# A change to a kernel

A Trainium2 kernel in raw Bass. Each change is traced through the code before it is run; then its result is given, and at the end why.

## The inputs

From the reference program:

~~~python
kernel_name = 'mk_vit_tower_d1_tok_img4096_r4_139fcb'
~~~

The reference program's inputs, by name, type and shape:

~~~text
x: float32 [16, 128, 64, 2]
L0_tok_log_dt: float32 [128]
L0_tok_B: float32 [128, 64, 2]
L0_tok_inv_A_real: float32 [128, 64]
L0_tok_A_imag: float32 [128, 64]
L0_attn_wq: float32 [1024, 1024]
L0_attn_wk: float32 [1024, 1024]
L0_attn_wv: float32 [1024, 1024]
L0_attn_wo: float32 [1024, 1024]
L0_ffn_qweight_t: int8 [1024, 1024]
L0_ffn_wscale: float32 [1024]
L0_ffn_bias: float32 [1024]
~~~

## The kernel

This version passes the check below. Parts that the changes do not touch are left out, as marked.

~~~python
from contextlib import ExitStack
import concourse.bass as bass
from concourse import mybir
F32 = mybir.dt.float32
F16 = mybir.dt.float16
BF16 = mybir.dt.bfloat16
I32 = mybir.dt.int32
I8 = mybir.dt.int8
ALU = mybir.AluOpType
ACT = mybir.ActivationFunctionType
AX_X = mybir.AxisListType.X
P = 128
# ... lines 13 to 41 left out
def vit_block(nc, x, log_dt, B, inv_A_real, A_imag, wq, wk, wv, wo, w8, wscale, bias, consts, out):
    NB, H, L = out.shape
# ... lines 44 to 47 left out
    HC = 8
    NCH = H // HC
    NS = P // NA
    assert (NB * NA, H, HEADS * HD, tuple(x.shape)) == (P, P, L, (2, P, H, NB))
    V, K, Q, O = range(4)
# ... lines 53 to 56 left out
    with ExitStack() as ctx:
        def sb(name, shape, dt=F32, c=ctx):
            return c.enter_context(nc.sbuf_tensor(name, shape, dt))
        def sem(name):
            return ctx.enter_context(nc.semaphore(name))
        def sems(name):
            return [sem(f"{name}0"), sem(f"{name}1")]
# ... lines 64 to 70 left out
        def both(halves, r):
            return halves.rearrange("p (f r n) -> p f r n", f=2, r=2)[:, :, r]
        def split(rows_):
            return rows_.rearrange("p (f n) -> p f n", f=2)
# ... lines 75 to 85 left out
        consts_in = sem("consts_in")
        wt = sb("wt", [P, 4, NA, 2, 2, HALF], F16)
        wf = sb("wf", [P, NA, L], BF16)
        kl = sb("kl", [P, L])
        xs = sb("xs", [P, 2, L], F16)
        xt = sb("xt", [P, 2, 2, 4, P], F16)
        vh = sb("vh", [P, HEADS, HD + 1], F16)
        vl = sb("vl", [P, HEADS, HD], F16)
        pj = ctx.enter_context(nc.psum_tensor("pj", [P, 2, HALF], F32))
        AHEAD = 2
        blocks = wt[:].rearrange("p m k f r n -> p (m k) (f r n)").bitcast(F32)
        mats = [wv, wk, wq, wo]
        w_in = [sem(f"w_in{j}") for j in range(4 * NA)]
        abs_rdy, abs_summed = sem("abs_rdy"), sem("abs_summed")
        scale_rdy, chain_w = sem("scale_rdy"), sem("chain_w")
        tile_scaled, tile_high, tile_low = sem("tile_scaled"), sem("tile_high"), sem("tile_low")
# ... lines 102 to 108 stand in the diff
        def part_of(space, start, *dims):
            size = 1
            for d in dims:
                size *= d
            t = space[:, start:start + size]
            names = "abcd"[:len(dims)]
            if len(dims) > 1:
                t = t.rearrange(f"p ({' '.join(names)}) -> p {' '.join(names)}", **{c: d for c, d in zip(names[1:], dims[1:])})
            return t, start + size
        def staged(j):
            return blocks[:, j + AHEAD]
        SUM_ORDER = (V, O, K, Q)
        def scales_before(m):
            return SUM_ORDER.index(m)
        def power(dve, chain, allmx, ms):
            chain(dve.tensor_scalar(allmx, allmx, 1e-30, None, ALU.max))
            chain(dve.tensor_scalar(allmx.bitcast(I32), allmx.bitcast(I32), 0x7F800000, None, ALU.bitwise_and))
            chain(dve.reciprocal(wscl[:, ms], allmx))
            chain(dve.tensor_scalar(unscale[:, ms], allmx, 1.0 / W_TOP, None, ALU.mult))
            dve.tensor_scalar(wscl[:, ms], wscl[:, ms], W_TOP, None, ALU.mult).then_inc(scale_rdy, 1)
        def scaled_tile(j):
            return wscl[:, j // NA:j // NA + 1], wt[:, j // NA, j % NA]
        NEXT_LAST, LAST_ROWS = NCH - 2, NCH - 1
        def values_bank(n, hf):
            return ops[:, hf].rearrange("p k t -> p (k t)") if n == LAST_ROWS else pj[:, hf]
        def load_rows(sp, n, rows_):
            for parity in k_stored:
                sp.wait_ge(parity, 16 * (n + 1))
            if n == 0:
                sp.wait_ge(abs_rdy, 2 * NA)
# ... lines 139 to 146 stand in the diff
            if n == LAST_ROWS:
# ... lines 148 to 154 stand in the diff
                    else:
                        sp.wait_ge(v_full, 2 * n)
                sp.dma_start_transpose(turned[:, f].rearrange("p r k t -> p (r k) t"), hs_(halves, f, L)).then_inc(rows_turned[f], 16)
        def store_rows(sp, n, halves):
            sp.wait_ge(x_low, n + 1)
            sp.dma_start(x_dram.rearrange("h c n -> (h c) n")[P * n:P * n + P], halves).then_inc(x_stored, 16)
        def store_values(sp, n):
            sp.wait_ge(v_high, 2 * (n + 1))
            sp.wait_ge(v_low, 2 * (n + 1))
            sp.dma_start(vh_dram.rearrange("h c n -> (h c) n")[P * n:P * n + P], vh[:].rearrange("p j d -> p (j d)")).then_inc(v_stored, 16)
            sp.dma_start(vl_dram.rearrange("h c n -> (h c) n")[P * n:P * n + P], vl[:].rearrange("p j d -> p (j d)")).then_inc(v_stored, 16)
        def half_statistics(dve, n, which, src, hf):
            last = dve.bn_stats(st[:, which, 6 * hf:6 * hf + 6], hs_(src, hf))
            if hf:
                last.then_inc((sum1, sum2)[which], 1)
                dve.wait_ge((sum1, sum2)[which], n + 1)
                dve.bn_aggr(st[:, which, 12:14], st[:, which, 0:12]).then_inc(stats_rdy[which], 1)
        def normed(dve, n, which, dst, src):
# ... lines 173 to 179 stand in the diff
            normed(dve, n, 0, rows_, rows_).then_inc(x_rdy, 1)
        roots = [0]
        def inverse_root(pool, n, which):
            pool.wait_ge(stats_rdy[which], n + 1)
            variance, root, half, poly = (st[:, which, c:c + 1] for c in (13, 16, 17, 18))
            shrink, top = ((minus_xhalf, x3halves), (minus_half, three_halves))[which]
            todo = ((variance, variance, eps, ALU.add), (root, variance, minus_half, ALU.pow),
                    (half, variance, shrink, ALU.mult), (poly, root, root, ALU.mult),
                    (poly, poly, half, ALU.mult), (poly, poly, top, ALU.add))
            for step in todo:
                pool.tensor_tensor(*step).then_inc(pch, 1)
                roots[0] += 1
                pool.wait_ge(pch, roots[0])
            pool.tensor_tensor(st[:, which, 19:20], root, poly, ALU.mult).then_inc(root_rdy[which], 1)
        def rows_high(act, n, rows_, halves):
            act.wait_ge(x_rdy, n + 1)
            if n == 0:
                act.wait_ge(abs_rdy, 2 * NA)
            elif n != LAST_ROWS:
                act.wait_ge(x_stored, 16 * n)
                for half in rows_turned:
                    act.wait_ge(half, 16 * n)
            act.activation(both(halves, 0), split(rows_), ACT.Copy).then_inc(x_high, 1)
        def rows_low(pool, n, rows_, halves):
            pool.wait_ge(x_high, n + 1)
            pool.tensor_tensor(both(halves, 1), split(rows_), both(halves, 0), ALU.subtract).then_inc(x_low, 1)
        def values_high(act, n, hf):
            act.wait_ge(v_full, 2 * n + hf + 1)
            need(act, v_stored, 32 * n)
            act.activation(vh[:, 16 * hf:16 * hf + 16, 0:HD], values_bank(n, hf).rearrange("p (j d) -> p j d", d=HD), ACT.Copy,
                           scale=V_SHIFT / X_SCALE).then_inc(v_high, 1)
        def values_low(dve, n, hf):
            dve.wait_ge(v_high, 2 * n + hf + 1)
            hh = slice(16 * hf, 16 * hf + 16)
            dve.scalar_tensor_tensor(out=vl[:, hh], in0=values_bank(n, hf).rearrange("p (j d) -> p j d", d=HD), scalar=V_SHIFT / X_SCALE,
                                     in1=vh[:, hh, 0:HD], op0=ALU.mult, op1=ALU.subtract).then_inc(v_low, 1)
# ... lines 216 to 222 left out
        def values(pe, n, turned, hf, ks=range(NA)):
# ... lines 224 to 233 left out
            return product(pe, V, hf, values_bank(n, hf), lambda k: turned[:, k // 4, 0, k % 4], lambda k: turned[:, k // 4, 1, k % 4], v_full, ks)
        def values_in_parts(pe, n, turned):
            for part in range(2):
                for hf in range(2):
                    last = values(pe, n, turned, hf, range(4 * part, 4 * part + 4))
                if part == 0:
                    last.then_inc(v_half, 1)
        xs_rows = xs[:].rearrange("p r n -> p (r n)")
        with ExitStack() as s12:
            def tb(name, shape, dt=F32):
                return s12.enter_context(nc.sbuf_tensor(name, shape, dt))
            PARTS = 4
            HP, CP = H // PARTS, NCH // PARTS
            GP = HC // 4
            U, W, PT, RT = range(4)
            xq = tb("xq", [P, 2, 2, 2 * HC, NB])
# ... lines 250 to 256 left out
            fa = tb("fa", [P, 2, HC, NB, NA])
            wide = wf[:].rearrange("p k n -> p (k n)").bitcast(F32)
            rest = blocks[:, O * NA + AHEAD:(O + 1) * NA].rearrange("p j n -> p (j n)")
            mags, at = part_of(wide, 0, 2, HC, NA, NS)
            mags2, at = part_of(wide, at, 2, HC, NA, NS)
            fb, at = part_of(rest, 0, 2, HC, NB, NA)
# ... lines 263 to 272 left out
            out_stages = [kl[:], xs[:].rearrange("p r n -> p (r n)").bitcast(F32), xt[:].rearrange("p f r k t -> p (f r k t)").bitcast(F32),
# ... lines 274 to 278 left out
            k_full, k_taken = sem("k_full"), sem("k_taken")
            out_in = w_in[O * NA:]
            params_in, ones_rdy = sem("params_in"), sem("ones_rdy")
            x_in = sems("x_in")
            chain_s = sem("chain_s")
            turn_rdy, small_rdy, small_sin, plain_rdy = sem("turn_rdy"), sem("small_rdy"), sem("small_sin"), sem("plain_rdy")
            expo_rdy, frac_rdy = sem("expo_rdy"), sem("frac_rdy")
            z0_rdy, zp_rdy, zr_rdy, z8_rdy = sem("z0_rdy"), sem("zp_rdy"), sem("zr_rdy"), sem("z8_rdy")
            half_sin = sem("half_sin")
            sin0, sinp_rdy, sinr_rdy, sin8 = sem("sin0"), sem("sinp_rdy"), sem("sinr_rdy"), sem("sin8")
            tables_rdy, tab_rdy = sem("tables_rdy"), sem("tab_rdy")
            pq_rdy, rs_rdy, f1_rdy, sum_rdy = sem("pq_rdy"), sem("rs_rdy"), sem("f1_rdy"), sem("sum_rdy")
            def col(n):
                return wk1[:, n]
            dt, er, dec, theta, frac, f16, f128 = (col(n) for n in range(6, 13))
            ai, first_b, second_b = par[:, 2], par[:, 3], par[:, 4]
            def hs(q):
                return slice(q * HC, (q + 1) * HC)
            def hp(p):
                return slice(p * HP, (p + 1) * HP)
            def tab(kind, p=None):
                return tabs[:, kind] if p is None else tabs[:, kind, hp(p)]
            def over_entries(t, p, n):
                return t[:, hp(p)].unsqueeze(2).to_broadcast([P, HP, n])
            def counts(n):
# ... lines 304 to 315 stand in the diff
                return pj[:, 0] if m == O else ps_m[:]
            block = s12.enter_context(nc.Block(no_gpsimd_drain=True))
            @block.sync
            def _(sp):
                sp.dma_start(par[:, 0], log_dt).then_inc(params_in, 16)
                sp.dma_start(par[:, 1], inv_A_real).then_inc(params_in, 16)
                sp.dma_start(par[:, 2], A_imag).then_inc(params_in, 16)
                sp.dma_start(par[:, 3:5], B.rearrange("t p h -> p t h")).then_inc(params_in, 16)
                sp.dma_start(cst[:], consts).then_inc(consts_in, 16)
                def matrix(m):
                    for j in range(m * NA, (m + 1) * NA):
                        sp.dma_start(staged(j), mats[m][(j % NA) * P:(j % NA + 1) * P, :]).then_inc(w_in[j], 16)
                def out_tile(n):
                    if n >= STAGES:
                        sp.wait_ge(abs_rdy, NA + n - STAGES + 1)
                    sp.dma_start(out_stages[n % STAGES], wo[n * P:(n + 1) * P, :]).then_inc(out_in[n], 16)
                def x_pair(e):
                    if e >= 2:
                        sp.wait_ge(f1_rdy, 4 * (e - 1))
                    for part in range(2):
                        sp.dma_start(xq[:, e % 2, part], x[part][:, 2 * HC * e:2 * HC * (e + 1)]).then_inc(x_in[e % 2], 16)
                matrix(V)
                x_pair(0)
                for n in range(STAGES):
                    out_tile(n)
                matrix(K)
                x_pair(1)
                for n in range(STAGES, NA):
                    out_tile(n)
                matrix(Q)
# ... lines 346 to 361 stand in the diff
            def _(pool):
                n = [0]
                def chain(ins):
                    n[0] += 1
                    ins.then_inc(chain_s, 1)
                    pool.wait_ge(chain_s, n[0])
                def fraction(out_, scale_):
                    chain(pool.tensor_scalar(out_, frac, scale_, None, ALU.mult))
                    chain(pool.tensor_scalar(par[:, 0], out_, ROUND, None, ALU.add))
                    chain(pool.tensor_scalar(par[:, 0], par[:, 0], ROUND, None, ALU.subtract))
                    pool.tensor_tensor(out_, out_, par[:, 0], ALU.subtract).then_inc(frac_rdy, 1)
                pool.memset(ones[:], 1.0).then_inc(ones_rdy, 1)
                pool.memset(vh[:, :, HD:HD + 1], 1.0).then_inc(ones_set, 1)
                pool.wait_ge(consts_in, 16)
                pool.wait_ge(params_in, 64)
                chain(pool.tensor_scalar(first_b, first_b, column(C_SIGN2), None, ALU.mult))
                chain(pool.tensor_scalar(second_b, second_b, 2.0, None, ALU.mult))
                pool.wait_ge(turn_rdy, 2)
                fraction(f16, 16.0)
                pool.wait_ge(frac_rdy, 1)
                fraction(f128, 128.0)
                pool.wait_ge(frac_rdy, 2)
                chain(pool.tensor_tensor(par[:, 0], er, er, ALU.mult))
                chain(pool.tensor_tensor(par[:, 1], ai, ai, ALU.mult))
                pool.tensor_tensor(col(15), par[:, 0], par[:, 1], ALU.add).then_inc(plain_rdy, 1)
                def lows(js):
                    for j in js:
                        _, dst = scaled_tile(j)
                        pool.wait_ge(tile_high, j + 1)
# ... lines 391 to 400 stand in the diff
                n = [0]
                def chain(ins):
                    n[0] += 1
                    ins.then_inc(chain_w, 1)
                    dve.wait_ge(chain_w, n[0])
                def stt(out_, in0, scalar, in1, op0, op1):
                    return dve.scalar_tensor_tensor(out=out_, in0=in0, scalar=scalar, in1=in1, op0=op0, op1=op1)
                def tt(out_, in0, in1, op):
                    return dve.tensor_tensor(out_, in0, in1, op)
                def first_angles(p):
                    chain(tt(ya, over_entries(frac, p, NS), counts(NS), ALU.mult))
                    chain(dve.tensor_scalar(ta, ya, ROUND, None, ALU.add))
                    stt(ya, ta, ROUND, ya, ALU.subtract, ALU.subtract).then_inc(z0_rdy, 1)
                def second_angles(p):
                    chain(tt(y1, over_entries(f16, p, NA), counts(NA), ALU.mult))
# ... lines 416 to 491 left out
                def scale(m):
                    dve.wait_ge(abs_summed, (scales_before(m) + 1) * NA)
                    chain(dve.tensor_reduce(allmx[:, m:m + 1], sum_bank(m), AX_X, ALU.max))
                    power(dve, chain, allmx[:, m:m + 1], slice(m, m + 1))
# ... lines 496 to 500 left out
                chain(dve.tensor_scalar(col(0), theta, 1.0 / TWO_PI, ROUND, ALU.mult, ALU.add))
                chain(dve.tensor_scalar(col(0), col(0), ROUND, None, ALU.subtract))
                for part in (PI2_HI, PI2_MID, PI2_LO):
                    chain(stt(theta, col(0), -part, theta, ALU.mult, ALU.add))
                dve.tensor_scalar(frac, theta, 1.0 / TWO_PI, None, ALU.mult).then_inc(turn_rdy, 1)
                dve.wait_ge(turn_rdy, 2)
                dve.wait_ge(consts_in, 16)
                first_angles(0)
                chain(dve.tensor_scalar(col(4), frac, ROUND, None, ALU.add))
                stt(col(3), col(4), ROUND, frac, ALU.subtract, ALU.subtract).then_inc(small_rdy, 1)
                decay_step()
                dve.wait_ge(frac_rdy, 1)
                second_angles(0)
                dve.wait_ge(frac_rdy, 2)
                block_angles(0)
                coefficients()
# ... lines 517 to 526 stand in the diff
                    if q >= 2:
                        dve.wait_ge(k_full, (q - 1) * GP)
                    tq = ps_t[:, q % 2, 0:4 * HC * NA].rearrange("p (t h e) -> p t h e", t=4, e=NA)
# ... lines 530 to 537 stand in the diff
                            dve.wait_ge(rs_rdy, q + 1)
# ... lines 539 to 554 stand in the diff
                            first_angles(p + 1)
                            second_angles(p + 1)
                            block_angles(p + 1)
                        if q % CP == 1:
# ... lines 559 to 568 stand in the diff
                    for n in ns:
                        j = SUMMED_TILES[n]
                        if j // NA == O:
                            act.wait_ge(out_in[j % NA], 16)
                        else:
                            act.wait_ge(w_in[j], 16)
                        if n >= 2:
                            act.wait_ge(abs_summed, n - 1)
                        tile = out_stages[j % NA % STAGES] if j // NA == O else staged(j)
                        act.activation(ring[:, n % 2], tile, ACT.Abs).then_inc(abs_rdy, 1)
                def copied(q):
                    act.wait_ge(tables_rdy, q // CP + 1)
                    if q >= 2:
                        act.wait_ge(f1_rdy, 2 * (q - 1))
                    act.activation(ps_t[:, q % 2, 0:4 * HC * NA].rearrange("p (t n) -> p t n", t=4),
                                   tabs[:, :, hs(q)].rearrange("p t h e -> p t (h e)"), ACT.Copy).then_inc(tab_rdy, 1)
# ... lines 585 to 615 left out
                    act.activation(y8, y8, ACT.Sin, scale=-SIN_SCALE).then_inc(sin8, 1)
                absolutes(range(4))
                act.wait_ge(turn_rdy, 1)
                for e, entries, step in ((stab, NS, 1.0), (tab(PT), NA, 16.0), (tab(U), NA, 128.0)):
                    for k in range(entries):
                        last = act.activation(e[:, :, k], dec, ACT.Exp, scale=step * k)
                    last.then_inc(expo_rdy, 1)
                act.wait_ge(small_rdy, 1)
                act.activation(col(4), col(3), ACT.Sin, scale=-SIN_SCALE).then_inc(small_sin, 1)
                act.activation(col(5), col(3), ACT.Sin, scale=-0.5 * SIN_SCALE).then_inc(small_sin, 1)
                act.wait_ge(consts_in, 16)
                sines(0)
                absolutes(range(4, NA + STAGES))
                copied(0)
                copied(1)
                absolutes(range(NA + STAGES, EARLY_ABS))
# ... lines 632 to 663 stand in the diff
                    for n in ns:
                        j = SUMMED_TILES[n]
                        if n >= 2 * NA and n % NA == 0:
                            pe.wait_ge(scale_rdy, n // NA)
                        pe.wait_ge(abs_rdy, n + 1)
                        for hf in range(2):
                            last = pe.matmul(sum_bank(j // NA), ones[:], ring[:, n % 2, hf * HALF:(hf + 1) * HALF],
                                             start=(j % NA, hf) == (0, 0), stop=(j % NA, hf) == (NA - 1, 1))
                        last.then_inc(abs_summed, 1)
# ... lines 673 to 680 stand in the diff
                        g = (q * HC + h) // 4
                        if h % 4 == 0 and g >= 3:
                            pe.wait_ge(k_taken, g - 2)
                        o = ps_k[:, g % 3, h % 4]
                        for f in (fa, fb):
                            last = pe.matmul(o, f[:, q % 2, h].rearrange("p c a -> p (c a)"), mags[:, q % 2, h].rearrange("p s t -> p (s t)"),
                                             start=f is fa, stop=f is fb)
                        if h % 4 == 3:
# ... lines 689 to 694 stand in the diff
        qr = sb("qr", [P, 2, HALF])
        qs = sb("qs", [P, 2, 2, HALF], F16)
        qt, kt = sb("qt", [P, 2, 2, 4, P], F16), sb("kt", [P, 2, 2, 4, P], F16)
        pr = sb("pr", [P, 2, 4, P])
        o = sb("o", [P, HEADS, HD])
        osp = sb("osp", [P, 2, 2, HALF], F16)
        ot = sb("ot", [P, 2, 2, 4, P], F16)
        q8t = sb("q8t", [P, NA, P], BF16)
        wsc, bia = sb("wsc", [P, L]), sb("bia", [P, L])
        negmax = sb("negmax", [P, WAVES, 4])
        rden = sb("rden", [P, 2, 4])
        coef = sb("coef", [P, 5])
        quant = sb("quant", [P, 3])
        last_scale_of_ffn = sb("last_scale_of_ffn", [P, 1])[:]
        pt = wt[:, V, 1:4].rearrange("p b f r n -> p b (f r n)")[:, :, 0:2 * 4 * P].rearrange("p b (r j t) -> p b r j t", r=2, t=P)
        psp = wt[:, V, 4:7].rearrange("p b f r n -> p b (f r n)")[:, :, 0:2 * 4 * P].rearrange("p b (r n) -> p b r n", r=2)
        last_ot = wt[:, V, 7].rearrange("p f r n -> p (f r n)").rearrange("p (f r k t) -> p f r k t", f=2, r=2, t=P)
        last_rows_out = wt[:, Q, 0].rearrange("p f r n -> p (f r n)").bitcast(F32)
# ... lines 713 to 715 left out
        rows_in, coef_rdy = sem("rows_in"), sem("coef_rdy")
        h_in, stored = sems("h_in"), sems("stored")
        dch = sem("dch")
        masked, den_rdy = sem("masked"), sem("den_rdy")
        x_turned = sems("x_turned")
        q_full, q_sin, q_rot = sem("q_full"), sem("q_sin"), sem("q_rot")
        q_high, q_low, q_turned = sem("q_high"), sem("q_low"), sem("q_turned")
        k_full3, k_sin, k_rot = sem("k_full3"), sem("k_sin"), sem("k_rot")
        k_high, k_low, k_turned = sem("k_high"), sem("k_low"), sem("k_turned")
        v_in = sems("v_in")
        s_full, max_found, max_taken, p_rdy = sem("s_full"), sem("max_found"), sem("max_taken"), sem("p_rdy")
        ph_rdy, pl_rdy = sem("ph_rdy"), sem("pl_rdy")
        p_turned = [sem(f"p_turned{b}") for b in range(3)]
        pv_full, o_normed = sem("pv_full"), sem("o_normed")
        o_high, o_low, o_turned = sem("o_high"), sem("o_low"), sems("o_turned")
        op_full, op_taken = sem("op_full"), sem("op_taken")
        x2_rdy, hbias_rdy, q8_rdy, q8_turned = sem("x2_rdy"), sem("hbias_rdy"), sem("q8_rdy"), sem("q8_turned")
        f_full, f_taken, out_rdy = sem("f_full"), sem("f_taken"), sem("out_rdy")
        last_q8, last_q8_turned = sems("last_q8"), sems("last_q8_turned")
        last_out, ffn_scale_rdy = sems("last_out"), sem("ffn_scale_rdy")
# ... lines 736 to 750 left out
        xts = [xs_rows.rearrange("p (f r k t) -> p f r k t", f=2, r=2, t=P), xt[:]]
        last_rows, last_halves = o[:].rearrange("p h d -> p (h d)"), qs[:].rearrange("p a r n -> p (a r n)")
        w8_words = [t[:].bitcast(I32).rearrange("p (k c) -> p k c", c=L // 4) for t in (hb, tmp)]
        w8_in, w8_rdy = sem("w8_in"), sem("w8_rdy")
        out_high, out_low = sem("out_high"), sem("out_low")
        W_OUT = range(O * NA, (O + 1) * NA)
# ... lines 757 to 760 left out
        def _(sp):
            def load_residual(b):
                if b == 0:
                    sp.wait_ge(w8_rdy, 4)
                elif b == 1:
                    sp.wait_ge(x_low, NEXT_LAST + 1)
# ... lines 767 to 774 left out
            def normed_turned(b):
                if b == 0:
                    sp.wait_ge(x_stored, 16 * NCH)
                    for half in rows_turned:
                        sp.wait_ge(half, 16 * (NEXT_LAST + 1))
                elif b == 1:
                    sp.wait_ge(v_full, 2 * NCH)
# ... lines 782 to 784 left out
            def load_values(b, hf):
                if b == 0:
                    sp.wait_ge(v_stored, 32 * NCH)
# ... lines 788 to 810 left out
                if b < LAST:
                    need(sp, op_full, 2 * b)
                sp.dma_start_transpose(turned_outputs(b)[:, hf].rearrange("p r k t -> p (r k) t"),
                                       osp[:, hf].rearrange("p r n -> p (r n)")).then_inc(o_turned[hf], 16)
            def quantised_turned(b):
                sp.wait_ge(q8_rdy, b + 1)
                need(sp, f_full, 2 * b)
                sp.dma_start_transpose(q8t[:], q8).then_inc(q8_turned, 16)
            def last_quantised_turned(hf):
                sp.wait_ge(last_q8[hf], 1)
                sp.wait_ge(f_full, 2 * LAST)
                sp.dma_start_transpose(q8t[:, 4 * hf:4 * hf + 4], hs_(q8, hf)).then_inc(last_q8_turned[hf], 16)
            def last_stored(hf):
                sp.wait_ge(last_out[hf], 1)
                sp.dma_start(hs_(out[LAST], hf), hs_(stream(LAST), hf)).then_inc(stored[LAST % 2], 16)
# ... lines 826 to 832 stand in the diff
            turn_rows(sp, LAST_ROWS, xt[:], last_halves)
            store_rows(sp, LAST_ROWS, last_halves)
            normed_turned(0)
            store_values(sp, NEXT_LAST)
            for n, words in enumerate(w8_words):
                sp.dma_start(words, w8.rearrange("(k p) n -> p k n", p=P)[:, 4 * n:4 * n + 4]).then_inc(w8_in, 16)
            load_out(W_OUT[0:2])
            queries_turned(0, 0)
            keys_turned(0, 0)
            store_values(sp, LAST_ROWS)
            normed_turned(1)
            for hf in range(2):
                load_values(0, hf)
            for w in range(2):
                probabilities_turned(0, w)
# ... lines 848 to 921 left out
        def _(pool):
# ... lines 923 to 943 left out
            inverse_root(pool, NEXT_LAST, 0)
            rows_low(pool, NEXT_LAST, kl[:], xs_rows)
            inverse_root(pool, LAST_ROWS, 0)
            rows_low(pool, LAST_ROWS, last_rows, last_halves)
# ... lines 948 to 966 left out
            for i in range(1, LAST):
                for w in range(WAVES):
# ... lines 969 to 974 left out
                    if w == 7 and i < LAST - 1:
                        inverse_root(pool, i - 1, 1)
# ... lines 977 to 985 left out
            inverse_root(pool, LAST - 2, 1)
# ... lines 987 to 998 left out
            inverse_root(pool, LAST - 1, 1)
            outputs_low(LAST, 1)
            add_bias(LAST - 1)
            inverse_root(pool, LAST, 1)
            add_bias(LAST)
        @block.vector
        def _(dve):
# ... lines 1006 to 1072 left out
                    dve.wait_ge(rows_in, 32)
                dve.wait_ge(f_full, n)
                dve.scalar_tensor_tensor(out=product_, in0=ffn_bank(b, hf), scalar=factor, in1=hs_(wsc, hf),
                                         op0=ALU.mult, op1=ALU.mult).then_inc(f_taken, 1)
                dve.wait_ge(f_taken, n)
                if place == 0:
                    dve.wait_ge(hbias_rdy, b + 1)
                last = dve.tensor_tensor(hs_(stream(b), hf), hs_(stream(b), hf), product_, ALU.add)
                if b == LAST:
                    last.then_inc(last_out[hf], 1)
                elif place == 1:
                    last.then_inc(out_rdy, 1)
            def out_lows(js):
                for j in js:
                    dve.wait_ge(out_high, j % NA + 1)
                    dve.scalar_tensor_tensor(out=wt[:, O, j % NA, :, 1], in0=out_staged(j).rearrange("p (f n) -> p f n", f=2),
# ... lines 1089 to 1094 stand in the diff
                                      ALU.mult, ALU.mult).then_inc(coef_rdy, 1)
            dve.tensor_scalar(coef[:, 4:5], unscale[:, V:V + 1], unscale[:, O:O + 1], 1.0 / V_SHIFT,
                              ALU.mult, ALU.mult).then_inc(coef_rdy, 1)
            dve.wait_ge(coef_rdy, 5)
            rows_normed(dve, NEXT_LAST, kl[:])
            rows_statistics(dve, LAST_ROWS, last_rows)
            values_low(dve, NCH - 3, 0)
            rows_normed(dve, LAST_ROWS, last_rows)
            values_low(dve, NCH - 3, 1)
            for hf in range(2):
                values_low(dve, NEXT_LAST, hf)
            values_low(dve, LAST_ROWS, 0)
            queries_rotated(0, 0)
            keys_rotated(0, 0)
            values_low(dve, LAST_ROWS, 1)
            for w in range(3):
# ... lines 1111 to 1201 left out
        def _(act):
# ... lines 1203 to 1225 left out
                need(act, pl_rdy, g - 1)
                for j in range(4):
                    last = act.activation(pr[:, g % 2, j], sc[:, w % 4, j], ACT.Exp, bias=negmax[:, w, j:j + 1])
                last.then_inc(p_rdy, 1)
                act.wait_ge(p_rdy, g + 1)
                need(act, p_turned[g % 3], 16 * (g // 3))
                act.activation(psp[:, g % 3, 0], pr[:, g % 2].rearrange("p j t -> p (j t)"), ACT.Copy).then_inc(ph_rdy, 1)
            def outputs_high(b, hf):
                act.wait_ge(o_normed, WAVES * b + 4 * hf + 4)
                need(act, o_turned[hf], 16 * b)
                act.activation(osp[:, hf, 0], hs_(o[:].rearrange("p h d -> p (h d)"), hf), ACT.Copy).then_inc(o_high, 1)
            def out_highs(js):
                for j in js:
                    act.wait_ge(w_in[j], 32)
                    if j % NA >= AHEAD:
# ... lines 1241 to 1246 stand in the diff
            rows_high(act, LAST_ROWS, last_rows, last_halves)
            for hf in range(2):
                values_high(act, NEXT_LAST, hf)
            values_high(act, LAST_ROWS, 0)
            act.wait_ge(coef_rdy, 5)
            queries_sine(0, 0)
            queries_high(0, 0)
            keys_sine(0, 0)
            keys_high(0, 0)
            values_high(act, LAST_ROWS, 1)
            probabilities(0, 0)
            queries_sine(0, 1)
            probabilities(0, 1)
            queries_high(0, 1)
            probabilities(0, 2)
# ... lines 1262 to 1317 left out
        def _(pe):
            def queries(b, hf, ks=range(NA)):
                pe.wait_ge(x_turned[b % 2], 16 * (b // 2 + 1))
                product(pe, Q, hf, pj[:, 0], lambda k: xts[b % 2][:, k // 4, 0, k % 4], lambda k: xts[b % 2][:, k // 4, 1, k % 4], q_full, ks)
            def keys(b, hf, ks=range(NA)):
                product(pe, K, hf, pj[:, 1], lambda k: xts[b % 2][:, k // 4, 0, k % 4], lambda k: xts[b % 2][:, k // 4, 1, k % 4], k_full3, ks)
            def projected(b, hf, ks=range(NA)):
# ... lines 1325 to 1329 left out
                product(pe, O, hf, projected_bank(b, hf), lambda k: turned_outputs(b)[:, k // 4, 0, k % 4],
                        lambda k: turned_outputs(b)[:, k // 4, 1, k % 4], op_full, ks)
            def scores(b, hf):
# ... lines 1333 to 1335 left out
                for c in range(4):
                    for n, (qp, kp) in enumerate(((0, 0), (0, 1), (1, 0))):
                        for r in range(4):
                            g = slice(HD * r, HD * r + HD)
# ... lines 1340 to 1362 left out
            for hf in range(2):
                values(pe, NCH - 3, xt, hf)
# ... lines 1365 to 1367 left out
            values(pe, LAST_ROWS, xt, 0)
# ... lines 1369 to 1372 left out
            values(pe, LAST_ROWS, xt, 1)
# ... lines 1374 to 1381 left out
            pe.wait_ge(v_low, 2 * NCH)
# ... lines 1383 to 1530 left out
~~~

## The check

Each version is built for the chip and then run in the instruction-level simulator with its race detector on. The run must end, and the outputs must be finite and agree with the reference within bounds. A version can fail by a data race, a semaphore race, a deadlock, NaN or inf, wrong values, a read of memory that it has not written, or a refusal by the build. The simulator fills memory that was never written with NaN and refuses most reads of bytes that still belong to an earlier tile. The race detector takes semaphore waits and drains, with what follows from them, as order. Queue order serves between TensorE's matmuls and transposes, except in the row-tile case below; on another engine it does not order a compute instruction's write after an earlier compute instruction's read, whatever the distance. It also counts as data races, when nothing orders them, two engines on one PSUM bank and 32-partition quadrant, reads included; two matmuls from different row tiles of one tiling mode into one bank and quadrant; and two Pool instructions in which different Q7 cores both read or both write the same 16 partitions, the cores being counted from each operand's start partition. A wait on an engine's compute instruction covers its earlier compute instructions. Most reads of SBUF or PSUM bytes last written under another tensor's name are refused, padding included.

## Change 1, to the kernel above

~~~diff
--- before.py
+++ after.py
@@ -102,7 +102,7 @@
         k_stored = sems("k_stored")
         pch, sum1, sum2 = sem("pch"), sem("sum1"), sem("sum2")
         stats_rdy, root_rdy = sems("stats"), sems("root")
-        rows_loaded, x_rdy, x_high, x_low = sem("rows_loaded"), sem("x_rdy"), sem("x_high"), sem("x_low")
+        rows_loaded, x_rdy, x_high, x_low = sems("rows_loaded"), sem("x_rdy"), sem("x_high"), sem("x_low")
         rows_turned, x_stored = sems("rows_turned"), sem("x_stored")
         v_half, last_turned = sem("v_half"), sem("last_turned")
         ones_set, v_full, v_high, v_low, v_stored = sem("ones_set"), sem("v_full"), sem("v_high"), sem("v_low"), sem("v_stored")
@@ -139,8 +139,8 @@
             if n != LAST_ROWS:
                 need(sp, x_low, n - 1)
             src = k_dram.rearrange("h (c a) s -> (h c) (a s)", a=NA)
-            sp.dma_start(rows_, src[P * n:P * n + P]).then_inc(rows_loaded, 16)
-        def turn_rows(sp, n, turned, halves):
+            sp.dma_start(rows_, src[P * n:P * n + P]).then_inc(rows_loaded[n % 2], 16)
+        def turn_rows(sp, n, turned, halves, fs=range(2)):
             sp.wait_ge(x_low, n + 1)
             if n == 0:
                 sp.wait_ge(abs_rdy, 2 * NA)
@@ -148,7 +148,7 @@
                 sp.wait_ge(v_full, 2 * (n - 1))
                 sp.dma_start_transpose(turned.rearrange("p f r k t -> p (f r k) t"), halves).then_inc(last_turned, 16)
                 return
-            for f in range(2):
+            for f in fs:
                 if 0 < n < NEXT_LAST:
                     if f == 0:
                         sp.wait_ge(v_half, n)
@@ -173,7 +173,7 @@
             dve.wait_ge(root_rdy[which], n + 1)
             return dve.tensor_scalar(dst, src, st[:, which, 12:13], st[:, which, 19:20], ALU.subtract, ALU.mult)
         def rows_statistics(dve, n, rows_):
-            dve.wait_ge(rows_loaded, 16 * (n + 1))
+            dve.wait_ge(rows_loaded[n % 2], 16 * (n // 2 + 1))
             for hf in range(2):
                 half_statistics(dve, n, 0, rows_, hf)
         def rows_normed(dve, n, rows_):
@@ -304,12 +304,12 @@
                 return count[:, 0:n].unsqueeze(1).to_broadcast([P, HP, n])
             SUMMED_TILES = [m * NA + k for m in SUM_ORDER for k in range(NA)]
             EARLY_ABS = 2 * NA
-            ABS_AT = {2: (16, 17), 3: (18, 19), 4: (20, 21), 5: (22, 23),
+            ABS_AT = {3: (16, 17), 4: (18, 19), 5: (20, 21), 6: (22, 23),
                       7: (24, 25), 8: (26, 27), 9: (28, 29), 10: (30, 31)}
             FIRST_HALVES = (0, 1)
             HALVES_AT = {0: (2, 3, 4), 1: (5, 6, 7), 8: (8, 9), 9: (10, 11), 10: (12, 13), 11: (14, 15),
                          12: (16, 17), 13: (18, 19), 14: (20, 21), 15: (22, 23)}
-            SCALED_AT = {2: O, 7: K, 11: Q}
+            SCALED_AT = {3: O, 7: K, 11: Q}
             def rows_of(n):
                 return (kl, kl2)[n % 2][:]
             def sum_bank(m):
@@ -346,16 +346,22 @@
                 def group_stored(g):
                     sp.wait_ge(k_taken, g + 1)
                     sp.dma_start(k_dram[4 * g:4 * g + 4].rearrange("h r s -> r h s"), kst[:, g % 2]).then_inc(k_stored[g % 2], 16)
-                for q in range(NCH):
-                    if q >= 1:
+                for q in range(NCH + 1):
+                    if q in (1, 2):
                         load_rows(sp, q - 1, rows_of(q - 1))
-                    if q >= 2:
-                        turn_rows(sp, q - 2, xt[:], xs_rows)
-                        store_rows(sp, q - 2, xs_rows)
+                    if q >= 4:
+                        load_rows(sp, q - 2, rows_of(q - 2))
+                        turn_rows(sp, q - 3, xt[:], xs_rows, range(2) if q < NCH else range(1))
+                        store_rows(sp, q - 3, xs_rows)
+                    if q == NCH:
+                        break
                     group_stored(2 * q)
-                    if q >= 3:
-                        store_values(sp, q - 3)
+                    if q >= 4:
+                        store_values(sp, q - 4)
                     group_stored(2 * q + 1)
+                    if q == 3:
+                        turn_rows(sp, 0, xt[:], xs_rows)
+                        store_rows(sp, 0, xs_rows)
                     if q >= 2 and q % 2 == 0 and q + 2 < NCH:
                         x_pair(q // 2 + 1)
             @block.gpsimd
@@ -391,10 +397,10 @@
                         pool.tensor_tensor(dst[:, :, 1], staged(j).rearrange("p (f n) -> p f n", f=2), dst[:, :, 0],
                                            ALU.subtract).then_inc(tile_low, 1)
                 lows(FIRST_HALVES)
-                for q in range(NCH):
-                    if q >= 2:
-                        inverse_root(pool, q - 2, 0)
-                        rows_low(pool, q - 2, rows_of(q - 2), xs_rows)
+                for q in range(NCH + 1):
+                    if q >= 3:
+                        inverse_root(pool, q - 3, 0)
+                        rows_low(pool, q - 3, rows_of(q - 3), xs_rows)
                     lows(HALVES_AT.get(q, ()))
             @block.vector
             def _(dve):
@@ -517,10 +523,8 @@
                 step_tables(0)
                 block_tables(0)
                 scale(V)
-                for q in range(NCH):
-                    p, e, within = q // CP, q // 2, slice(q % 2 * HC, (q % 2 + 1) * HC)
-                    if q >= 3:
-                        rows_statistics(dve, q - 2, rows_of(q - 2))
+                def factors(q):
+                    e, within = q // 2, slice(q % 2 * HC, (q % 2 + 1) * HC)
                     if q % 2 == 0:
                         dve.wait_ge(x_in[e % 2], 32 * (e // 2 + 1))
                     dve.wait_ge(tab_rdy, q + 1)
@@ -530,8 +534,8 @@
                     for m, own, kind, done in ((mags, qtab, PT, pq_rdy), (mags2, stab, RT, rs_rdy)):
                         tt(m[:, q % 2], tq[:, kind].unsqueeze(3).to_broadcast([P, HC, NA, NS]),
                            own[:, hs(q)].unsqueeze(2).to_broadcast([P, HC, NA, NS]), ALU.mult).then_inc(done, 1)
-                    if q >= 3:
-                        rows_normed(dve, q - 2, rows_of(q - 2))
+                    if q >= 4:
+                        rows_normed(dve, q - 3, rows_of(q - 3))
                     for f, part, kind in ((fa, 0, U), (fb, 1, W)):
                         if f is fb:
                             dve.wait_ge(pq_rdy, q + 1)
@@ -539,16 +543,21 @@
                             tt(mags[:, q % 2], mags[:, q % 2], mags2[:, q % 2], ALU.add).then_inc(sum_rdy, 1)
                         tt(f[:, q % 2], tq[:, kind].unsqueeze(2).to_broadcast([P, HC, NB, NA]),
                            xq[:, e % 2, part, within].unsqueeze(3).to_broadcast([P, HC, NB, NA]), ALU.mult).then_inc(f1_rdy, 1)
-                    if q == 3:
+                for q in range(NCH):
+                    p = q // CP
+                    if q >= 4:
+                        rows_statistics(dve, q - 3, rows_of(q - 3))
+                    if q == 4:
                         step_tables(1)
                         block_tables(1)
-                    if q >= 3:
-                        values_low(dve, q - 3, 0)
-                    if q == 2:
+                    factors(q)
+                    if q >= 4:
+                        values_low(dve, q - 4, 0)
+                    if q == 3:
+                        rows_statistics(dve, 0, rows_of(0))
                         first_angles(1)
-                        rows_statistics(dve, 0, rows_of(0))
+                        rows_normed(dve, 0, rows_of(0))
                         second_angles(1)
-                        rows_normed(dve, 0, rows_of(0))
                         block_angles(1)
                     if p in (1, 2):
                         if q % CP == 0:
@@ -559,10 +568,13 @@
                             step_tables(p + 1)
                         if q % CP == 2:
                             block_tables(p + 1)
-                    if q >= 3:
-                        values_low(dve, q - 3, 1)
+                    if q >= 4:
+                        values_low(dve, q - 4, 1)
                     if q in SCALED_AT:
                         scale(SCALED_AT[q])
+                rows_statistics(dve, NCH - 3, rows_of(NCH - 3))
+                rows_normed(dve, NCH - 3, rows_of(NCH - 3))
+                values_low(dve, NCH - 4, 0)
             @block.scalar
             def _(act):
                 def absolutes(ns):
@@ -632,32 +644,35 @@
                 highs(FIRST_HALVES)
                 for q in range(NCH):
                     tiles = HALVES_AT.get(q, ())
-                    if q >= 3:
-                        rows_high(act, q - 2, rows_of(q - 2), xs_rows)
-                    if q == 3:
+                    if q >= 4:
+                        rows_high(act, q - 3, rows_of(q - 3), xs_rows)
+                    if q == 4:
                         act.wait_ge(ones_set, 1)
-                    if q >= 3:
-                        values_high(act, q - 3, 0)
+                    if q >= 4:
+                        values_high(act, q - 4, 0)
                         highs(tiles)
-                        values_high(act, q - 3, 1)
+                        values_high(act, q - 4, 1)
                     evacuate(2 * q)
                     if q in (0, 1):
                         copied(q + 2)
                     if q == 0:
                         highs(tiles[0:1])
                     if q == 3:
-                        copied(4)
-                    if q >= 3 and q + 2 < NCH:
+                        rows_high(act, 0, rows_of(0), xs_rows)
+                    if q >= 4 and q + 2 < NCH:
                         copied(q + 2)
                     evacuate(2 * q + 1)
                     if q < 2:
                         highs(tiles[1 - q:])
-                    if q == 2:
-                        rows_high(act, 0, rows_of(0), xs_rows)
+                    if q == 3:
                         sines(1)
+                        copied(4)
+                        copied(5)
                     if q % CP == 0 and 0 < q // CP < PARTS - 1:
                         sines(q // CP + 1)
                     absolutes(ABS_AT.get(q, ()))
+                rows_high(act, NCH - 3, rows_of(NCH - 3), xs_rows)
+                values_high(act, NCH - 4, 0)
             @block.tensor
             def _(pe):
                 def sums(ns):
@@ -673,8 +688,8 @@
                 pe.wait_ge(ones_rdy, 1)
                 sums(range(EARLY_ABS))
                 for q in range(NCH):
-                    if q >= 3:
-                        values_in_parts(pe, q - 3, xt)
+                    if q >= 4:
+                        values_in_parts(pe, q - 4, xt)
                     pe.wait_ge(f1_rdy, 2 * (q + 1))
                     pe.wait_ge(sum_rdy, q + 1)
                     for h in range(HC):
@@ -689,6 +704,7 @@
                             last.then_inc(k_full, 1)
                         if h == 3 and q:
                             sums(ABS_AT.get(q - 1, ()))
+                values_in_parts(pe, NCH - 4, xt)
         hb = sb("hb", [P, L])
         tmp = sb("tmp", [P, L])
         sinp = sb("sinp", [P, HALF])
@@ -826,7 +842,9 @@
             def load_out(js):
                 for j in js:
                     sp.dma_start(out_staged(j), wo[(j % NA) * P:(j % NA + 1) * P, :]).then_inc(w_in[j], 16)
+            turn_rows(sp, NCH - 3, xt[:], xs_rows, range(1, 2))
             load_rows(sp, LAST_ROWS, last_rows)
+            store_values(sp, NCH - 4)
             turn_rows(sp, NEXT_LAST, ot[:], xs_rows)
             store_rows(sp, NEXT_LAST, xs_rows)
             store_values(sp, NCH - 3)
@@ -1089,6 +1107,7 @@
                                              scalar=wscl[:, O:O + 1], in1=wt[:, O, j % NA, :, 0],
                                              op0=ALU.mult, op1=ALU.subtract).then_inc(out_low, 1)
             rows_statistics(dve, NEXT_LAST, kl[:])
+            values_low(dve, NCH - 4, 1)
             for n, (m, sc_) in enumerate(((Q, HD ** -0.5 / X_SCALE), (K, 1.0 / X_SCALE))):
                 for r, t in enumerate((cosine, sine)):
                     dve.tensor_scalar(coef[:, 2 * n + r:2 * n + r + 1], t, unscale[:, m:m + 1], sc_,
@@ -1241,6 +1260,7 @@
                         act.wait_ge(out_low, j % NA - AHEAD + 1)
                     act.activation(wt[:, O, j % NA, :, 0], out_staged(j).rearrange("p (f n) -> p f n", f=2), ACT.Copy,
                                    scale=wscl[:, O:O + 1]).then_inc(out_high, 1)
+            values_high(act, NCH - 4, 1)
             rows_high(act, NEXT_LAST, kl[:], xs_rows)
             for hf in range(2):
                 values_high(act, NCH - 3, hf)
~~~

### Trace

**Step 1. The hunks.**
- `rows_loaded` becomes two semaphores.
- `load_rows` increments `rows_loaded[n % 2]`. `turn_rows` gains `fs`. `rows_statistics` waits for `16 * (n // 2 + 1)`.
- `ABS_AT` moves tiles 16..23 to q = 3..6. `SCALED_AT` moves O to q = 3.
- SP loop runs to `NCH + 1`. Turns and row stores lag by 3, value stores by 4. Chunk 0 is turned at the end of q = 3.
- Pool: roots and lows lag by 3, one extra trip.
- DVE: `factors(q)` is a function. Tables(1) move to q = 4 before it, angles(1) to q = 3, and there is a tail for 13 and (12,0).
- ACT: the same lags, `copied(4)` and `copied(5)` after `sines(1)`, and a tail.
- PE: values lag by 4, with a tail for 12.
- Second block: `turn_rows(13, f=1)`, `store_values(12)`, `values_low(12,1)` and `values_high(12,1)` are added.

Constants: `HALVES_AT` reaches 15, so NCH = 16. With L = 1024 and HALF = 512, NA = 8. CP = 4, GP = 2, NEXT_LAST = 14, LAST_ROWS = 15.

**Step 2. Does the split count hold?** Even chunks 0..14 give eight increments on `[0]`; n = 14 waits 128. Odd chunks 1..15 give eight on `[1]`; n = 15 waits 16*(7+1) = 128. Loads 2 and 3 can now be in flight together, but on different semaphores. Load 2 waits `x_low` >= 1, which follows the statistics of chunk 0. Load 14 waits `x_low` >= 13, and load 15 follows on SP with its own earlier partner, 13, consumed inside the first block. No mixed increments. The printed semaphores number about 150.

**Step 3. SP, first trips.** q=1 loads 0 (groups 0, 1). q=2 loads 1 into `kl2`, then issues `x_pair(2)`. q=3 stores groups 6 and 7, then waits `x_low` >= 1. Can that be met? DVE q=3: `factors(3)` waits `tab_rdy` 4 (`copied(3)` is at ACT q=1) and `k_full` 4. Then come statistics 0, `first_angles(1)`, and `rows_normed(0)`, which needs Pool q=3, `inverse_root(0)`. ACT q=3: evacuate(6), `rows_high(0)` on `x_rdy` 1, evacuate(7). Pool then runs `rows_low(0)`. The chain never comes back to SP's turn of 0.

**Step 4. Tables for part 1.** ACT runs `sines(1)` after evacuate(7); its angles come from DVE q=3. `copied(4)` needs `tables_rdy` 2. DVE q=4 does `rows_statistics(1)` (load 1 already issued) and tables(1) before `factors(4)` waits `tab_rdy` 5. ACT reaches `copied(4)` without a value from `factors(4)`. `copied(5)` needs `f1_rdy` 2*4 = 8, given by `factors(3)`, the last reader of slot 1 of `ps_t`. Had `copied(5)` needed 10 the engines would have locked; it does not.

**Step 5. q=4 on the others.** SP: load 2 waits `k_stored` 48 on both parities (groups 4, 5) and `x_low` 1. `turn_rows(1)` waits `x_low` 2, then `v_half` 1 and `v_full` 2. PE starts q=4 with `values_in_parts(0)` on turn 0. ACT: `rows_high(1)` waits stores and turns of 0, all issued at SP q=3. `ones_set` is waited before `values_high(0,0)`. DVE: `rows_normed(1)` inside `factors(4)`, then `values_low(0,0)`. `store_values(0)` waits 2 and 2, met by ACT and DVE q=4. `x_pair(3)` waits `f1_rdy` 8 and serves q=6.

**Step 6. Scales and sums.** Can pj[:, 0] be overwritten before `scale(O)` reads it? `scale(O)` ends DVE q=3; values 0 starts PE q=4. The waits inside `values` (lines 224 to 233) are left out. Formerly `rows_normed(0)` also came before `scale(O)` in the same trip, so the turn of 0 never covered the read; whatever wait guarded it is by count and still applies. PE `sums((16,17))` at q=4 waits `scale_rdy` 2, given at DVE q=3. Tiles 22, 23 are made at ACT q=6 and summed at PE q=7, h=3; `scale(K)` at the end of DVE q=7 waits `abs_summed` 24. PE needs only `factors(7)` for that. K highs begin at q=8, and tile 24 waits `scale_rdy` 3. All met.

**Step 7. The `st` buffer.** `bn_aggr` of chunk n writes `st[12:14]`, which `rows_normed(n-1)` reads on the same engine; queue order would not serve there. `dve.wait_ge((sum1, sum2)[which], n + 1)` waits on a later `bn_stats` and so covers that read. For chunk 0 to 1 this holds, and for the tail 12 to 13 too. In place on rows: the same wait covers both `bn_stats` reads before `rows_normed` writes.

**Step 8. Middle trip, q=9.** SP: load 7 (`x_low` 6, groups 14, 15), turn 6 (`x_low` 7 from Pool q=9; `v_full` 12 from values 5, PE q=9). DVE: statistics 6, loaded at SP q=8. ACT: `rows_high(6)` needs store 5 and turn 5 from SP q=8. `values_high(5,0)` needs `v_stored` 160, stores 0..4, the last at SP q=8. The trip closes.

**Step 9. Tail of block one.** q=15 loads 13. DVE tail: statistics 13 (`rows_loaded[1]` 112 = 7 loads), normed 13 with Pool q=16, `values_low(12,0)` on `v_high` 25. ACT: `rows_high(13)` needs 208 on stores and turns, all of 0..12, then `values_high(12,0)` needs `v_stored` 384 from `store_values(11)` at q=15. PE: values 12 on turn 12. SP q=16: load 14 needs `x_low` 13 and groups 28, 29; turn 13 f=0 waits `v_half` 13; store 13; break before a group 32 could be awaited. Chunk 13 in `kl2` is finished by Pool's `rows_low(13)` inside the block, so `kl2` need not cross it; `kl`, `xs`, `xt`, `vh`, `vl`, `pj` do, and all are allocated outside `s12`.

**Step 10. Block two.** SP: turn 13 f=1 (`x_low` 14, `v_full` 26), load 15, `store_values(12)` on 26 and 26. ACT first does `values_high(12,1)` with `v_stored` 384; DVE `values_low(12,1)` follows statistics 14, whose load is already issued. Then `rows_high(14)` needs `rows_turned` 224 on both, with f=1 from SP's first instruction. `values_high(13,0)` needs 416, which `store_values(12)` supplies. DVE's later `values_low(13,0)` stands behind statistics 15, whose load SP issues before that store. No cycle. Up to chunk 14, each chunk's stores and turns on a shared semaphore follow a wait for the previous chunk's. Values 13 on pj[:, 1] against the late reads of (12,1) rests on the omitted `values` waits, the same count rule as in the loop, where PE also runs ahead of the readers.

**Step 11. Scratch.** Angles(1) moved from after `factors(2)` to after `factors(3)`. If `ya`, `ta` or `y1` shared bytes with an odd slot of `mags` or `fa`, PE reads would race; those views (lines 250 to 272) are left out in part. The visible `part_of` calls advance `at`, which gives disjoint ranges. Reuse of angles for part 2 at q=4 follows the `pq_rdy` wait in `factors(4)`, which covers tables(1). `factors` uses `q`, `e`, `within`, all defined in it; `p` is only used outside.

**Step 12. Weighing.** No printed line yields a fault. The riskiest new access is turn 13 f=1 into `xt[:, 1]` after the block boundary, over what values 12 reads in block one; `v_full` >= 26 closes it. Remaining doubt lies in the unseen `values` waits and scratch aliases. The forecast is a pass.

Verdict before the run: it passes the check (chance of passing: 83 in 100).

### Result

The version passed the check. It also gave the right result on a Trainium2 chip.

## Why change 1 passed

A near version failed with a semaphore race:

~~~text
SemaphoreRace: SP (I-153) increments semaphore 149:rows_loaded from 48 to 64 and is not ordered after DVE (I-1007)'s wait for it >= 48, which can be met by SP (I-131) (incremented it to 48) and also by this update: on hardware the wait may pass after either.
~~~

From that version to this one:

~~~diff
--- before.py
+++ after.py
@@ -103,5 +103,5 @@
         pch, sum1, sum2 = sem("pch"), sem("sum1"), sem("sum2")
         stats_rdy, root_rdy = sems("stats"), sems("root")
-        rows_loaded, x_rdy, x_high, x_low = sem("rows_loaded"), sem("x_rdy"), sem("x_high"), sem("x_low")
+        rows_loaded, x_rdy, x_high, x_low = sems("rows_loaded"), sem("x_rdy"), sem("x_high"), sem("x_low")
         rows_turned, x_stored = sems("rows_turned"), sem("x_stored")
         v_half, last_turned = sem("v_half"), sem("last_turned")
@@ -140,5 +140,5 @@
                 need(sp, x_low, n - 1)
             src = k_dram.rearrange("h (c a) s -> (h c) (a s)", a=NA)
-            sp.dma_start(rows_, src[P * n:P * n + P]).then_inc(rows_loaded, 16)
+            sp.dma_start(rows_, src[P * n:P * n + P]).then_inc(rows_loaded[n % 2], 16)
         def turn_rows(sp, n, turned, halves, fs=range(2)):
             sp.wait_ge(x_low, n + 1)
@@ -174,5 +174,5 @@
             return dve.tensor_scalar(dst, src, st[:, which, 12:13], st[:, which, 19:20], ALU.subtract, ALU.mult)
         def rows_statistics(dve, n, rows_):
-            dve.wait_ge(rows_loaded, 16 * (n + 1))
+            dve.wait_ge(rows_loaded[n % 2], 16 * (n // 2 + 1))
             for hf in range(2):
                 half_statistics(dve, n, 0, rows_, hf)
~~~

The easiest place to break is load completion: `load_rows(sp, q - 2, ...)` can issue chunk n while DVE has not yet passed its wait for chunk n-1, because `need(sp, x_low, n - 1)` proves only that chunk n-2 is finished. With one semaphore, the near version's message reports this. The increment from 48 to 64 is chunk 3's load, by the counts, and the wait for 48 is `rows_statistics` of chunk 2. Nothing orders that wait, or the increment to 48 that it counts, before the increment.

The message points to the deciding rule: an increment that can also meet a wait must be ordered after it, or after the increments that the wait counted. The DMA page gives the hazard behind it: two DMAs in flight on one semaphore can fill each other's count.

Here `.then_inc(rows_loaded[n % 2], 16)` puts neighbouring loads on different semaphores. The previous load on the same one is n-2. Its DVE wait comes before statistics, normalising and `rows_low`, hence before the `x_low` count of n-1 that load n needs. Load 15 skips that `need`, but `turn_rows` of chunk 13 has already waited for `x_low` >= 14. The wait `16 * (n // 2 + 1)` matches: chunk 2 needs 32, chunk 13 needs 112, and chunks 14 and 15 need 128.

The earlier kernel also passed with one semaphore; what ordered its loads there is not settled here from the printed lines.

The trace in hindsight. The forecast was right. Step 2 decided it: it paired load 2 with `x_low` >= 1 and load 14 with 13, and found "No mixed increments". It closed load 15 by chunk 13 being "consumed inside the first block"; the `x_low` >= 14 wait makes that firm. One aside is false: step 4 says that the engines would have locked had `copied(5)` needed 10. `factors(4)` gives `f1_rdy` 10 and needs only `tab_rdy` 5, from `copied(4)`, which ACT issues before `copied(5)`; a need of 12 would have locked. The forecast did not rest on it.

Step 12 ranked turn 13 of `xt` as the riskiest access, whereas the near run shows the load semaphore was the critical place. Steps 6 and 10 leaned on the left-out waits in `values`; step 11 leaned on partly unprinted scratch views and on the unprinted bodies of the table and angle functions. The pass settles those doubts for the simulator. The chip run gave the right result but does not prove every order.

To carry over. When a software pipeline's lag is changed so that another DMA may be issued before the consumer's wait for the previous one, check for each semaphore that the next increment is ordered after the last wait it could meet, or after the increments which that wait counts, and recount the waits after a split by parity.
